# A change to a kernel

A Trainium2 kernel in raw Bass. Each change is traced through the code before it is run; then its result is given, and at the end why.

## The inputs

From the reference program:

~~~python
kernel_name = 'mk_adj_resnorm_d2_adj_r2_696db3'
~~~

The reference program's inputs, by name, type and shape:

~~~text
x: float32 [128, 128, 256]
adj: float32 [128, 128]
L0_gnn_weight: float32 [256, 256]
L0_gnn_bias: float32 [256]
L1_gnn_w3_w: float32 [256, 512]
L1_gnn_w3_b: float32 [256]
L1_gnn_u3_w: float32 [256, 256]
L1_gnn_u3_b: float32 [256]
L1_gnn_w4_w: float32 [256, 512]
L1_gnn_w4_b: float32 [256]
L1_gnn_w5_w: float32 [256, 512]
L1_gnn_w5_b: float32 [256]
L1_gnn_u5_w: float32 [256, 256]
L1_gnn_u5_b: float32 [256]
~~~

## The kernel

This version passes the check below. Parts that the changes do not touch are left out, as marked.

~~~python
from contextlib import ExitStack
import concourse.bass as bass
from concourse import mybir
F32 = mybir.dt.float32
F32R = mybir.dt.float32r
ALU = mybir.AluOpType
ACT = mybir.ActivationFunctionType
P = 128
G = 4
C = 2
Q = 32
BLOCKS = P // Q
STEPS = 3
EPS = 1e-5
def gnn_kernel(nc, x, adj_t, w0, b0, w3_t, w4_t, w5_t, u3_t, u5_t, biases, out):
    B, N, D = x.shape
    assert N == P and D == C * P and B % G == 0
    GROUPS = B // G
    COLS = G * N
    WIDE = C * COLS
    RUN = G * Q
    MOVED = 16 * BLOCKS
    X_RING = 4
    H_RING = 8
    NAT_RING = 8
    FOUR = 4
    ROUND = FOUR * STEPS
    SLOTS = GROUPS * STEPS
    LAST = GROUPS - 1
    def at(s):
        return FOUR * (s // ROUND) + s % FOUR, s % ROUND // FOUR
    def slot_of(g, t):
        return ROUND * (g // FOUR) + FOUR * t + g % FOUR
# ... lines 34 to 39 stand in the diff
    SUM = {g: PRODUCT[g] + 1 for g in LATER}
    MEASURE = {g: PRODUCT[g] + 2 for g in LATER}
    NORM = {g: PRODUCT[g] + 3 for g in LATER}
    BLOCKS_AT = {g: 6 if g == FOUR else NORM[g] for g in LATER}
    def group_at(s, stage, behind=0):
        for g in LATER:
            if stage[g] + behind == s:
                return g
        return None
    def turned_in_a_blocks(g):
# ... lines 50 to 55 stand in the diff
        return [g for g in range(LAST) if output_slot(g) + (offset if g < LATE else last_offset) == s]
    def early_output_at(s, offset):
        return [g for g in output_at(s, offset) if g < LATE]
    SUM_UP = 1
    MEAN, SPREAD, RESULT, STORE = 3, 4, 4, 5
    LAST_RESULT, LAST_STORE = 2, 3
    LATE = GROUPS - FOUR
    END = output_slot(LAST) + LAST_STORE
    MOVES = []
    for s in range(END + 1):
# ... lines 66 to 68 left out
    nth_move = {step: m for m, step in enumerate(MOVES)}
    x_groups = x.rearrange("(n b) m d -> n m b d", b=G)
    out_groups = out.rearrange("(n b) m d -> n m b d", b=G)
    with ExitStack() as ctx:
        def sb(name, shape, dt=F32):
            return ctx.enter_context(nc.sbuf_tensor(name, shape, dt))
        def sem(name):
            return ctx.enter_context(nc.semaphore(name))
        def some(n, make, name, *args):
            return [make(f"{name}_{'abcdefgh'[i]}", *args) for i in range(n)]
        def scratch(name):
# ... lines 80 to 86 stand in the diff
        minus_half, minus_one, eps = sb("minus_half", [P, G]), sb("minus_one", [P, G]), sb("eps", [P, G])
        w0_raw = sb("w0_raw", [P, C, D])
        w0_hi, w0_lo = sb("w0_hi", [P, C, D], F32R), sb("w0_lo", [P, C, D], F32R)
        NAMES = ("w4", "u3", "w5", "w3", "u5")
        gate_hi = {n: sb(f"{n}_hi", [P, C, D], F32R) for n in NAMES}
        gate_lo = {n: sb(f"{n}_lo", [P, C, D], F32R) for n in NAMES}
        x_in = some(X_RING, sb, "x_in", [P, G, D])
        ax_hi, ax_lo = sb("ax_hi", [P, C, COLS], F32R), sb("ax_lo", [P, C, COLS], F32R)
        h0_nat = some(NAT_RING, sb, "h0_nat", [P, BLOCKS, C, RUN])
        h0_blocks = sb("h0_blocks", [P, BLOCKS, C * RUN])
        h_t = some(H_RING, sb, "h_t", [P, BLOCKS, C, RUN])
        h_hi, h_lo = sb("h_hi", [P, C, COLS], F32R), sb("h_lo", [P, C, COLS], F32R)
        h_blocks = some(2, sb, "h_blocks", [P, BLOCKS, C * RUN])
        h_landed = some(2, sb, "h_landed", [P, BLOCKS, C, RUN])
        nat_hi, nat_lo = sb("nat_hi", [P, C, COLS], F32R), sb("nat_lo", [P, C, COLS], F32R)
        a_blocks, a_landed = sb("a_blocks", [P, BLOCKS, C, RUN]), sb("a_landed", [P, BLOCKS, C, RUN])
        a_hi, a_lo = some(2, sb, "a_hi", [P, C, COLS], F32R), some(2, sb, "a_lo", [P, C, COLS], F32R)
        rh = sb("rh", [P, C, COLS])
        rh_hi, rh_lo = sb("rh_hi", [P, C, COLS], F32R), sb("rh_lo", [P, C, COLS], F32R)
        z_sb, hv = sb("z_sb", [P, C, COLS]), sb("hv", [P, C, COLS])
        result = some(2, sb, "result", [P, G, D])
        def as_weights(buffer):
            return buffer[:, :, :].rearrange("p b (k o) -> p (b k) o", o=D)
# ... lines 110 to 112 left out
        def norm_buffers(name):
            return (sb(name + "_sums", [P, G, 6]), sb(name + "_meanvar", [P, G, 2]),
                    sb(name + "_var_eps_sb", [P, G]), sb(name + "_rstd_sb", [P, G]),
                    sb(name + "_mean_rstd", [P, G]), sb(name + "_shift", [P, G]))
        h0_norm, out_norm = norm_buffers("h0"), norm_buffers("out")
        def pass_buffers(name):
            return sb(name + "_total", [P, G]), sb(name + "_neg_mean", [P, G]), sb(name + "_spread", [P, G])
        x_pass, out_pass = pass_buffers("x"), pass_buffers("out")
        to_neg_mean, sixteen = sb("to_neg_mean", [P, G]), sb("sixteen", [P, G])
        h0_scratch, x_scratch = scratch("h0_scratch"), scratch("x_scratch")
        h_scratch, a_scratch = some(2, scratch, "h_scratch"), some(2, scratch, "a_scratch")
        def bank_pair(name):
            return ctx.enter_context(nc.psum_tensor(name, [P, C, COLS], F32))
        ps_r, ps_h, ps_a, ps_l = bank_pair("ps_r"), bank_pair("ps_h"), bank_pair("ps_a"), bank_pair("ps_l")
        first_state = {g: h_t[(g + 2) % H_RING] for g in (LAST - 1, LAST)}
        last_sum = a_blocks[:, :, :, :].rearrange("p j c x -> p (j c x)").rearrange("p (c x) -> p c x", c=C)
        last_result = x_in[LAST % X_RING]
# ... lines 130 to 133 left out
        def by_node(ps):
            return ps[:, :, :].rearrange("p c (b d) -> p (c b) d", d=D)
        def flat(tensor):
            return tensor[:, :, :].rearrange("p c x -> p (c x)")
        def flat_blocks(tensor):
            return tensor[:, :, :, :].rearrange("p j c x -> p (j c x)")
        def by_batch_and_chunk(tensor):
            return tensor[:, :, :].rearrange("p c (r n) -> p (c r) n", n=N)
        def in_batches(h0):
            return h0[:, :, :, :].rearrange("p i c x -> p (i c x)").rearrange("p (b d) -> p b d", d=D)
        def first_banks(g):
# ... lines 145 to 152 stand in the diff
            return tensor[:, :, :].rearrange("p c (j x) -> p c j x", j=BLOCKS)
        def result_rows(g):
            return h0_nat[g % NAT_RING] if g < LAST - 1 else h_landed[nth_move[g, STEPS - 1] % 2]
# ... lines 156 to 161 stand in the diff
        x_eps_added, x_rstd_ready, x_scaled = sem("x_eps_added"), sem("x_rstd_ready"), sem("x_scaled")
        out_summed, out_centred, out_spread_ready = sem("out_summed"), sem("out_centred"), sem("out_spread_ready")
        out_eps_added, out_rstd_ready, out_scaled = sem("out_eps_added"), sem("out_rstd_ready"), sem("out_scaled")
        half_biased = sem("half_biased")
        x_blocks_ready, x_written, x_moved = sem("x_blocks_ready"), sem("x_written"), sem("x_moved")
        xt_hi_ready, xt_lo_ready, xw_done = sem("xt_hi_ready"), sem("xt_lo_ready"), sem("xw_done")
        xw_hi_ready, xw_lo_ready = sem("xw_hi_ready"), sem("xw_lo_ready")
        x_loaded, out_stored = some(X_RING, sem, "x_loaded"), some(2, sem, "out_stored")
        h0_written, h0_moved = sem("h0_written"), sem("h0_moved")
        h0_again = {g: sem(f"h0_again_{g}") for g in (LAST - 1, LAST)}
# ... lines 172 to 175 left out
        w0_hi_ready, w0_ready = sem("w0_hi_ready"), sem("w0_ready")
# ... lines 177 to 180 left out
        ax_done, y_done, a_done = sem("ax_done"), sem("y_done"), sem("a_done")
        u_done, r_done, z_done, h_done = sem("u_done"), sem("r_done"), sem("z_done"), sem("h_done")
        ax_hi_ready, nat_hi_ready, h_hi_ready = sem("ax_hi_ready"), sem("nat_hi_ready"), sem("h_hi_ready")
# ... lines 184 to 186 left out
        ax_lo_ready, nat_lo_ready, h_lo_ready = sem("ax_lo_ready"), sem("nat_lo_ready"), sem("h_lo_ready")
# ... lines 188 to 199 left out
        x_biased = sem("x_biased")
# ... lines 201 to 205 left out
        def _(sp):
            def weights(w):
                return w.rearrange("(c p) o -> p c o", p=P)
            def load_gate(name, w):
                sp.dma_start(w_raw[name] if name in w_raw else u_raw[name], weights(w)).then_inc(gate_in[name], 16)
            def load(g):
                if g >= X_RING:
                    sp.wait_ge(h0_ready, g - X_RING + 1)
                sp.dma_start(x_in[g % X_RING][:, :, :], x_groups[g]).then_inc(x_loaded[g % X_RING], 16)
            def to_dram(dst, blocks, written):
                sp.dma_start(dst, blocks).then_inc(written, 16)
            def to_quadrants(landed, src, moved):
                by_target = src.rearrange("(i q) j e -> j q i e", q=Q)
                for to in range(BLOCKS):
                    sp.dma_start(landed[to * Q:(to + 1) * Q].rearrange("q i c x -> q i (c x)"),
                                 by_target[to]).then_inc(moved, 16)
            def write_a(s):
                n = s - FOUR
                half = n % 2
                sp.wait_ge(a_blocks_ready, n + 1)
                if n >= 2:
                    sp.wait_ge(a_moved[half], (n // 2) * MOVED)
                to_dram(a_scratch[half], a_blocks[:, :, :, :].rearrange("p j c x -> p j (c x)"), a_written[half])
            def read_a(s):
                n = s - FOUR
                half = n % 2
                sp.wait_ge(a_written[half], (n // 2 + 1) * 16)
                sp.wait_ge(a_lo_ready, s)
                to_quadrants(a_landed[:, :, :, :], a_scratch[half], a_moved[half])
            def write_h(m):
                half = m % 2
                sp.wait_ge(h_blocks_ready, m + 1)
                if m >= 2:
                    sp.wait_ge(h_moved[half], (m // 2) * MOVED)
                to_dram(h_scratch[half], h_blocks[half][:, :, :], h_written[half])
            def read_h(m):
                half = m % 2
                sp.wait_ge(h_written[half], (m // 2 + 1) * 16)
                if m >= 2:
                    g, t = MOVES[m - 2]
                    if t < STEPS - 1:
                        sp.wait_ge(nat_lo_ready, slot_of(g, t + 1) - FOUR + 1)
                    else:
                        sp.wait_ge(res_added, g + 1)
                to_quadrants(h_landed[half][:, :, :, :], h_scratch[half], h_moved[half])
            def write_h0(g):
                sp.wait_ge(h0_blocks_ready, g + 1)
                if g >= 1:
                    sp.wait_ge(h0_moved, g * MOVED)
                if g - 1 in h0_again:
                    sp.wait_ge(h0_again[g - 1], MOVED)
                to_dram(h0_scratch, h0_blocks[:, :, :], h0_written)
            def read_h0(g):
                sp.wait_ge(h0_written, (g + 1) * 16)
                if g >= H_RING:
                    sp.wait_ge(h_blocks_ready, nth_move[g - H_RING, STEPS - 1] + 1)
                to_quadrants(h_t[g % H_RING][:, :, :, :], h0_scratch, h0_moved)
            def read_h0_again(g):
                sp.wait_ge(h_blocks_ready, nth_move[g + 2 - H_RING, STEPS - 1] + 1)
                to_quadrants(first_state[g][:, :, :, :], h0_scratch, h0_again[g])
            def write_x(g):
                n = g - FOUR
                sp.wait_ge(x_blocks_ready, n + 1)
                if n >= 1:
                    sp.wait_ge(x_moved, n * MOVED)
                to_dram(x_scratch, flat_blocks(a_blocks).rearrange("p (i x) -> p i x", i=BLOCKS)
                        if turned_in_a_blocks(g) else h0_blocks[:, :, :], x_written)
            def read_x(g):
                sp.wait_ge(x_written, (g - FOUR + 1) * 16)
                if g >= H_RING:
                    sp.wait_ge(h_blocks_ready, nth_move[g - H_RING, STEPS - 1] + 1)
                to_quadrants(h_t[g % H_RING][:, :, :, :], x_scratch, x_moved)
            def store_last():
                for half, done in ((slice(0, G // 2), last_half), (slice(G // 2, G), last_out)):
                    sp.wait_ge(done, 1)
                    sp.dma_start(out_groups[LAST][:, half, :], last_result[:, half, :]).then_inc(last_stored, 16)
            def store(g):
                sp.wait_ge(out_ready, g + 1)
                sp.dma_start(out_groups[g], result[g % 2][:, :, :]).then_inc(out_stored[g % 2], 16)
# ... lines 285 to 291 stand in the diff
            load(3)
            load_gate("u3", u3_t)
            load_gate("w5", w5_t)
            load_gate("w3", w3_t)
            load_gate("u5", u5_t)
            sp.dma_start(bias_in[:, :, :], biases).then_inc(gate_bias_in, 16)
            write_h0(0)
            read_h0(0)
            load(4)
            load(5)
# ... lines 302 to 330 left out
            sp.wait_ge(out_stored[0], 16 * (GROUPS // 2))
            sp.wait_ge(out_stored[1], 16 * (GROUPS // 2 - 1))
            sp.wait_ge(last_stored, 32)
        @block.tensor
        def _(pe):
            def split_product(psum, name, hi, lo, start, stop, signal=None, wait=None, outputs=range(C)):
                w_hi, w_lo = gate_hi[name], gate_lo[name]
                for o in outputs:
                    for n, (w, v) in enumerate(((w_hi, hi), (w_lo, hi), (w_hi, lo))):
                        for c in range(C):
                            if wait is not None and o == 0:
                                wait(n, c)
                            mm = pe.matmul(psum[:, o, :], w[:, c, o * P:(o + 1) * P], v[:, c, :],
                                           start=start and n == 0 and c == 0, stop=stop and n == 2 and c == C - 1,
                                           skip_group_check=True)
                    if signal is not None:
# ... lines 347 to 363 stand in the diff
                                       adjt[:, :], start=True, stop=True)
# ... lines 365 to 375 stand in the diff
                mm.then_inc(y_done, 1)
            def first_product(g):
                pe.wait_ge(y_added, after(g - 1))
                pe.wait_ge(xt_lo_ready, g - FOUR + 1)
                hi, lo = by_batch_and_chunk(ax_hi), by_batch_and_chunk(ax_lo)
                for b in range(G):
                    for c in range(C):
                        for n, (v, w) in enumerate(((hi, w0_hi), (hi, w0_lo), (lo, w0_hi))):
                            mm = pe.matmul(by_node(ps_l)[:, b, :], v[:, b * C + c, :], w[:, c, :],
                                           start=n == 0 and c == 0, stop=n == 2 and c == C - 1,
                                           skip_group_check=True)
                mm.then_inc(xw_done, 1)
            def graph_of_product(g):
                pe.wait_ge(xw_lo_ready, g - FOUR + 1)
                for half in range(C):
                    for k, (w, v) in enumerate(((adj_hi, ax_hi), (adj_lo, ax_hi), (adj_hi, ax_lo))):
                        mm = pe.matmul(ps_l[:, half, :], w[:, :], v[:, half, :], start=k == 0, stop=k == 2,
                                       skip_group_check=True)
                mm.then_inc(y_done, 1)
            def graph_by_features(g):
                pe.wait_ge(h0_ready, g + 1)
                if g == 0:
                    pe.wait_ge(y_added, after(0))
# ... lines 399 to 401 left out
                for c in range(C):
                    for b in range(G):
                        mm = pe.matmul(ps_a[:, c, :].rearrange("p (j b e) -> p j b e", b=G, e=Q)[:, :, b, :],
# ... lines 405 to 407 left out
            def graph(s):
                n = s - FOUR
                if n < 0:
                    graph_by_features(s)
                    return
                pe.wait_ge(nat_hi_ready, n + 1)
                if n >= 1:
                    pe.wait_ge(a_blocks_ready, n)
                else:
                    pe.wait_ge(a_lo_ready, FOUR)
                for c in range(C):
                    for k, (w, v) in enumerate(((adj_hi, nat_hi), (adj_lo, nat_hi), (adj_hi, nat_lo))):
                        if c == 0 and k == 2:
                            pe.wait_ge(nat_lo_ready, n + 1)
                        mm = pe.matmul(ps_a[:, c, :], w[:, :], v[:, c, :], start=k == 0, stop=k == 2,
                                       skip_group_check=True)
                mm.then_inc(a_done, 1)
            def state_product(s):
# ... lines 426 to 430 left out
                if s == 0:
                    split_product(ps_r, "u3", h_hi, h_lo, False, True, r_done, h_parts)
                    return
                pe.wait_ge(z_ready, 2 * s)
                split_product(ps_r, "u3", h_hi, h_lo, True, False, None, h_parts, range(0, C - 1))
                split_product(ps_r, "u3", h_hi, h_lo, True, False, u_done, None, range(C - 1, C))
            def r_product(s):
# ... lines 438 to 443 left out
                if s == 0:
                    pe.wait_ge(gates_ready, 1)
                    split_product(ps_r, "w4", a_hi[half], a_lo[half], True, False, None, a_parts)
                else:
                    split_product(ps_r, "w4", a_hi[half], a_lo[half], False, True, r_done, a_parts)
            def candidate_product(s):
                half = s % 2
                if s == 0:
                    pe.wait_ge(gates_ready, 3)
                    pe.wait_ge(y_added, after(2))
                else:
                    pe.wait_ge(hv_ready, 2 * s)
                split_product(ps_h, "w5", a_hi[half], a_lo[half], True, False)
            def gates(s):
# ... lines 458 to 460 left out
                for o in range(C):
                    pe.wait_ge(r_ready, 2 * s + o + 1)
                    split_product(ps_r, "w3", a_hi[half], a_lo[half], False, True, z_done, None, range(o, o + 1))
                def rh_parts(k, c):
                    if k == 0:
                        pe.wait_ge(rh_hi_ready, 2 * s + c + 1)
                    if k == 2:
                        pe.wait_ge(rh_lo_ready, 2 * s + c + 1)
                if s == 0:
                    pe.wait_ge(gates_ready, 5)
                split_product(ps_h, "u5", rh_hi, rh_lo, False, True, h_done, rh_parts)
            def first_layer(s):
                if (g := group_at(s, PRODUCT)) is not None:
                    first_product(g)
# ... lines 475 to 493 stand in the diff
            pe.wait_ge(gates_ready, 2)
            state_product(0)
            graph(1)
            candidate_product(0)
            gates(0)
            for s in range(1, SLOTS):
                if s + 1 < SLOTS:
                    if s + 1 == FOUR:
                        pe.wait_ge(adj_ready, 1)
                    graph(s + 1)
# ... lines 504 to 506 left out
                candidate_product(s)
                gates(s)
            pe.wait_ge(ident_ready, 1)
            for c in range(C):
                pe.wait_ge(last_ready, c + 1)
                for b in range(G):
                    tr = pe.transpose(by_node(ps_l)[:, b, c * P:(c + 1) * P], last_sum[:, c, b * N:(b + 1) * N],
                                      ident[:, :])
            tr.then_inc(last_t_done, 1)
        @block.scalar
# ... lines 517 to 533 stand in the diff
                copy(by_batch_and_chunk(ax_hi).rearrange("p r (j e) -> p j r e", e=Q),
                     h_t[g % H_RING][:, :, :, :].rearrange("p j c (b e) -> p j (c b) e", e=Q)).then_inc(xt_hi_ready, 1)
            def product_high(g):
                act.wait_ge(xw_done, g - FOUR + 1)
                copy(flat(ax_hi), flat(ps_l)).then_inc(xw_hi_ready, 1)
            def result_batch(g, b):
                return result[g % 2][:, b, :].rearrange("p (c i f) -> p c i f", c=C, f=Q)
            def totals(rows, into, ready):
                for b in range(G):
                    total = act.activation(rows(b), rows(b), ACT.Identity, accum_out=into[:, b:b + 1])
                total.then_inc(ready, 1)
            def spreads(rows, squares, neg_mean, into, ready):
                for b in range(G):
                    spread = act.activation(squares(b), rows(b), ACT.Square, bias=neg_mean[:, b:b + 1],
                                            scale=1.0 / 16, accum_out=into[:, b:b + 1])
                spread.then_inc(ready, 1)
            def first_totals(g):
                act.wait_ge(y_added, after(g))
                totals(lambda b: x_in[g % X_RING][:, b, :], x_pass[0], x_summed)
            def first_spreads(g):
# ... lines 554 to 558 left out
                spreads(lambda b: x_in[g % X_RING][:, b, :], lambda b: in_batches(h0_nat[g % NAT_RING])[:, b, :], x_pass[1], x_pass[2], x_spread_ready)
# ... lines 560 to 567 left out
            def first_norm(g):
# ... lines 569 to 572 left out
                _, _, _, rstd, _, shift = h0_norm
                for b in range(G):
                    if g < FOUR:
                        nm = act.activation(in_batches(h0_nat[FOUR + g])[:, b, :], x_in[g % X_RING][:, b, :],
                                            ACT.Identity, bias=shift[:, b:b + 1], scale=rstd[:, b:b + 1])
                    else:
                        nm = act.activation(rows_of(h0_nat[g % NAT_RING], b),
                                            x_in[g % X_RING][:, b, :].rearrange("p (c i f) -> p c i f", c=C, f=Q),
# ... lines 581 to 583 left out
            def first_rows(g):
                act.wait_ge(h0_ready, g + 1)
                for b in range(G):
                    cp = copy(rows_of(h0_nat[g], b), in_batches(h0_nat[FOUR + g])[:, b, :].rearrange(
                        "p (c i f) -> p c i f", c=C, f=Q))
                cp.then_inc(rows_ready, 1)
            def result_norm(g):
# ... lines 591 to 593 left out
                _, _, _, rstd, _, shift = out_norm
# ... lines 595 to 599 left out
            def last_norm():
                act.wait_ge(last_shift, 1)
                _, _, _, rstd, _, shift = h0_norm
                for b in range(G // 2, G):
                    nm = act.activation(last_result[:, b, :], by_node(ps_l)[:, b, :],
                                        ACT.Identity, bias=shift[:, b:b + 1], scale=rstd[:, b:b + 1])
                nm.then_inc(last_out, 1)
            def node_high(s):
# ... lines 608 to 610 left out
                else:
                    act.wait_ge(y_done, after(FOUR - 1))
# ... lines 613 to 619 left out
                copy(flat(nat_hi), flat_blocks(src)).then_inc(nat_hi_ready, 1)
            def state_high(s):
# ... lines 622 to 624 left out
                elif s > 1:
# ... lines 626 to 630 left out
                copy(in_quadrants(h_hi), chunks_first(h_t[g % H_RING])).then_inc(h_hi_ready, 1)
            def graph_high(s):
# ... lines 633 to 635 left out
                if n < 0:
                    act.wait_ge(a_done, s + 1)
                    copy(a_hi[half][:, :, :], ps_a[:, :, :]).then_inc(a_hi_ready, 1)
                else:
                    act.wait_ge(a_moved[n % 2], (n // 2 + 1) * MOVED)
                    copy(in_quadrants(a_hi[half]), chunks_first(a_landed)).then_inc(a_hi_ready, 1)
            def gate_high(name):
                copy(gate_hi[name][:, :, :], gate_raw[name]).then_inc(gates_hi_ready, 1)
            def reset_gate(s):
                for c in range(C):
                    act.wait_ge(r_done, 2 * s + c + 1)
                    act.activation(rh[:, c, :], ps_r[:, c, :], ACT.Sigmoid, bias=bias_r[:, c:c + 1]).then_inc(r_ready, 1)
            def reset_high(s):
                for c in range(C):
                    act.wait_ge(rh_ready, 2 * s + c + 1)
                    copy(rh_hi[:, c, :], rh[:, c, :]).then_inc(rh_hi_ready, 1)
            def update_gate(s):
                if s >= 1:
                    act.wait_ge(h_ready, s)
                for c in range(C):
                    act.wait_ge(z_done, 2 * s + c + 1)
                    act.activation(z_sb[:, c, :], ps_r[:, c, :], ACT.Sigmoid, bias=bias_z[:, c:c + 1]).then_inc(z_ready, 1)
            def candidate(s, c):
# ... lines 659 to 669 stand in the diff
            act.wait_ge(gate_sum["w4"], 1)
            gate_high("w4")
            act.wait_ge(gate_in["u3"], 16)
            gate_high("u3")
            act.wait_ge(adj_in, 16)
            copy(adj_hi[:, :], adjt[:, :]).then_inc(adj_hi_ready, 1)
            graph_high(0)
            first_graph_high(3)
            state_high(0)
            first_norm(1)
# ... lines 680 to 734 left out
        def _(dve):
            def low_part(dst, full, hi):
                return dve.tensor_tensor(dst, full, hi.bitcast(F32), ALU.subtract)
            def statistics(norm, rows, measured, aggregated, g, consumed, batches=range(G)):
                sums, meanvar = norm[0], norm[1]
                for b in batches:
                    st = dve.bn_stats(sums[:, b, :], rows(b))
                st.then_inc(measured, 1)
                if g >= 1:
                    dve.wait_ge(consumed, g)
                dve.wait_ge(measured, g + 1)
# ... lines 746 to 773 stand in the diff
                earlier = [k for k in LATER if k < g and turned_in_a_blocks(k) == turned_in_a_blocks(g)]
                if earlier:
                    dve.wait_ge(x_written, (earlier[-1] - FOUR + 1) * 16)
                if not turned_in_a_blocks(g):
                    dve.wait_ge(h0_written, 16 * (FOUR + len([k for k in LATER if BLOCKS_AT[k] < TURN[g]])))
                dve.transpose(into.rearrange("p (i r e) -> p r i e", i=BLOCKS, e=Q),
                              x_in[g % X_RING][:, :, :].rearrange("p b (c i f) -> p (b c) i f", c=C, f=Q)
                              ).then_inc(x_blocks_ready, 1)
            def turned_low(g):
                dve.wait_ge(xt_hi_ready, g - FOUR + 1)
                parts = (by_batch_and_chunk(t).rearrange("p r (j e) -> p j r e", e=Q) for t in (ax_lo, ax_hi))
                lo, hi = parts
                low_part(lo, h_t[g % H_RING][:, :, :, :].rearrange("p j c (b e) -> p j (c b) e", e=Q),
                         hi).then_inc(xt_lo_ready, 1)
            def product_low(g):
                dve.wait_ge(xw_hi_ready, g - FOUR + 1)
                low_part(flat(ax_lo), flat(ps_l), flat(ax_hi)).then_inc(xw_lo_ready, 1)
            def first_sum(g):
                rows = x_in[g % X_RING]
                dve.wait_ge(y_done, after(g))
                dve.wait_ge(x_biased, g + 1)
                dve.tensor_tensor(rows[:, :, :], by_node(first_banks(g)), rows[:, :, :], ALU.add).then_inc(y_added, 1)
                if g < FOUR:
                    dve.wait_ge(y_added, after(g))
# ... lines 798 to 814 left out
            def residual(g):
# ... lines 816 to 820 left out
                if g < LAST - 1:
                    dve.tensor_tensor(rows[:, :, :, :], rows[:, :, :, :], h_landed[m % 2][:, :, :, :],
                                      ALU.add).then_inc(res_added, 1)
# ... lines 824 to 836 left out
            def graph_blocks(s):
# ... lines 838 to 843 left out
                tr = dve.transpose(flat_blocks(a_blocks).rearrange("p (x e) -> p x e", e=Q),
                                   flat(ps_a).rearrange("p (x f) -> p x f", f=Q))
                tr.then_inc(a_blocks_ready, 1)
            def node_low(s):
# ... lines 848 to 850 left out
                low_part(flat(nat_lo), flat_blocks(src), flat(nat_hi)).then_inc(nat_lo_ready, 1)
            def state_low(s):
                dve.wait_ge(h_hi_ready, s + 1)
                low_part(in_quadrants(h_lo), chunks_first(h_t[at(s)[0] % H_RING]),
                         in_quadrants(h_hi)).then_inc(h_lo_ready, 1)
            def graph_low(s):
                half = s % 2
                dve.wait_ge(a_hi_ready, s + 1)
                if s < FOUR:
                    low_part(a_lo[half][:, :, :], ps_a[:, :, :], a_hi[half][:, :, :]).then_inc(a_lo_ready, 1)
                else:
                    low_part(in_quadrants(a_lo[half]), chunks_first(a_landed),
                             in_quadrants(a_hi[half])).then_inc(a_lo_ready, 1)
            def reset(s):
# ... lines 865 to 869 left out
                for c in range(C):
                    dve.wait_ge(rh_hi_ready, 2 * s + c + 1)
                    low_part(rh_lo[:, c, :], rh[:, c, :], rh_hi[:, c, :]).then_inc(rh_lo_ready, 1)
            def update(s):
# ... lines 874 to 880 left out
                if at(s) == (LAST - 1, STEPS - 1):
                    dve.wait_ge(with_first, 1)
                    dve.tensor_tensor(state, in_quadrants(hv), chunks_first(first_state[LAST - 1]),
                                      ALU.add).then_inc(h_ready, 1)
                else:
                    dve.tensor_tensor(state, in_quadrants(hv), state, ALU.add).then_inc(h_ready, 1)
# ... lines 887 to 905 left out
            def last_update():
# ... lines 907 to 914 left out
                dve.tensor_tensor(batches_first(0), quadrants_first(hv, 0),
                                  first_state[LAST][:, :, 0, :].rearrange("p j (b e) -> p j b e", e=Q),
                                  ALU.add).then_inc(last_ready, 1)
# ... lines 918 to 920 left out
                dve.tensor_tensor(batches_first(1), quadrants_first(hv, 1), quadrants_first(rh, 1),
                                  ALU.add).then_inc(last_ready, 1)
            def last_statistics():
                sums, meanvar, _, rstd, _, _ = h0_norm
                dve.wait_ge(last_t_done, 1)
                for b in range(G):
                    st = dve.bn_stats(sums[:, b, :], by_node(ps_l)[:, b, :])
                st.then_inc(last_stats, 1)
                dve.wait_ge(last_stats, 1)
                for b in range(G):
                    mv = dve.bn_aggr(meanvar[:, b, :], sums[:, b, :])
                mv.then_inc(last_var, 1)
                dve.wait_ge(last_var, 1)
                dve.wait_ge(last_rstd, 1)
                for b in range(G // 2):
                    nm = dve.tensor_scalar(last_result[:, b, :], by_node(ps_l)[:, b, :], meanvar[:, b, 0:1],
                                           rstd[:, b:b + 1], ALU.subtract, ALU.mult)
                nm.then_inc(last_half, 1)
# ... lines 939 to 955 stand in the diff
            gate_low("w5")
            gate_low("w3")
            gate_low("u5")
            dve.wait_ge(gate_bias_in, 16)
            dve.tensor_tensor(bias_z[:, :], bias_in[:, 0, :], bias_in[:, 3, :], ALU.add)
            dve.tensor_tensor(bias_r[:, :], bias_in[:, 1, :], bias_in[:, 3, :], ALU.add)
            dve.tensor_tensor(bias_h[:, :], bias_in[:, 2, :], bias_in[:, 4, :], ALU.add).then_inc(biases_ready, 1)
            first_blocks(1)
            for s in range(END + 1):
                if FOUR <= s + 1 < SLOTS:
# ... lines 966 to 968 left out
                elif 1 <= s < SLOTS:
# ... lines 970 to 978 left out
                if s == 0:
                    graph_low(1)
                    first_sum(3)
                    state_low(1)
                elif s + 1 < SLOTS:
                    state_low(s + 1)
                    graph_low(s + 1)
                if s in (0, 1):
                    first_blocks(s + 2)
                if s == 1:
                    dve.wait_ge(adj_hi_ready, 1)
                    low_part(adj_lo[:, :], adjt[:, :], adj_hi[:, :]).then_inc(adj_ready, 1)
# ... lines 991 to 1000 left out
                for g in output_at(s, SUM_UP):
                    residual(g)
                if s == SLOTS - 1:
                    last_prepare()
                if s == SLOTS:
                    last_statistics()
        @block.gpsimd
        def _(pool):
            pool.memset(ident[:, :], 0.0).then_inc(idle_ready, 1)
            pool.memset(minus_half[:, :], -0.5)
# ... lines 1011 to 1022 stand in the diff
                rows = x_in[g % X_RING]
                pool.wait_ge(x_blocks_ready, g - FOUR + 1)
                for half, (produced, done) in enumerate(((a_done, s + 2), (h_ready, s))):
                    pool.wait_ge(produced, done)
                    b = slice(half * G // 2, (half + 1) * G // 2)
                    add = pool.tensor_tensor(rows[:, b, :], rows[:, b, :],
                                             bias_row[:, :].unsqueeze(1).to_broadcast([P, G // 2, D]), ALU.add)
                    add.then_inc(half_biased if half == 0 else x_biased, 1)
            def centre(buffers, n, summed, centred):
                total, neg_mean, _ = buffers
                pool.wait_ge(summed, n + 1)
                pool.tensor_tensor(neg_mean[:, :], total[:, :], to_neg_mean[:, :], ALU.mult).then_inc(centred, 1)
            def scale_of_passes(norm, buffers, n, spread_ready, eps_added, rstd_ready, scaled, shift_ready):
                _, _, var_eps, rstd, mean_rstd, shift = norm
                _, neg_mean, spread = buffers
                pool.wait_ge(spread_ready, n + 1)
                pool.tensor_tensor(var_eps[:, :], spread[:, :], eps[:, :], ALU.add).then_inc(eps_added, 1)
# ... lines 1040 to 1045 left out
            def scale_and_shift(norm, g, var_ready, eps_added, rstd_ready, mean_ready, shift_ready, used, earlier):
                _, meanvar, var_eps, rstd, mean_rstd, shift = norm
# ... lines 1048 to 1050 left out
                pool.tensor_tensor(var_eps[:, :], meanvar[:, :, 1], eps[:, :], ALU.add).then_inc(eps_added, 1)
# ... lines 1052 to 1056 left out
                pool.tensor_tensor(shift[:, :], mean_rstd[:, :], minus_one[:, :], ALU.mult).then_inc(shift_ready, 1)
            def first_scale(g):
                scale_and_shift(h0_norm, g, h0_var, h0_var_eps, h0_rstd, h0_mean, h0_shift, h0_ready, g)
            def add_first_state(g):
                pool.wait_ge(h_ready, slot_of(g, STEPS - 2) + 1)
                pool.wait_ge(h0_again[g], MOVED)
                pool.tensor_tensor(first_state[g][:, :, :, :], first_state[g][:, :, :, :], h_t[g % H_RING][:, :, :, :],
                                   ALU.add).then_inc(with_first, 1)
            def add_halves(name):
                pool.wait_ge(gate_in[name], 16)
# ... lines 1067 to 1074 stand in the diff
            first_scale(1)
            add_bias(3)
            add_halves("w3")
            pool.wait_ge(gate_sum["w4"], 1)
            pool.wait_ge(gate_sum["w3"], 1)
            pool.tensor_tensor(gate_raw["w3"], gate_raw["w3"], gate_raw["w4"], ALU.subtract).then_inc(gate_sum["w3"], 1)
            first_scale(2)
            first_scale(3)
            pool.wait_ge(ax_done, 1)
            pool.affine_select(out=ident[:, :], in_=ident[:, :], compare_op=ALU.not_equal, fill=1.0, base=0,
# ... lines 1085 to 1105 left out
def kernel(x, adj, L0_gnn_weight, L0_gnn_bias, L1_gnn_w3_w, L1_gnn_w3_b, L1_gnn_u3_w, L1_gnn_u3_b, L1_gnn_w4_w,
# ... lines 1107 to 1113 left out
    arrays = {
# ... lines 1115 to 1117 left out
        "b0": np.ascontiguousarray(L0_gnn_bias).reshape(1, -1),
# ... lines 1119 to 1131 left out
~~~

## The check

Each version is built for the chip and then run in the instruction-level simulator with its race detector on. The run must end, and the outputs must be finite and agree with the reference within bounds. A version can fail by a data race, a semaphore race, a deadlock, NaN or inf, wrong values, a read of memory that it has not written, or a refusal by the build. The simulator fills memory that was never written with NaN and refuses most reads of bytes that still belong to an earlier tile.

## Change 1, to the kernel above

~~~diff
--- before.py
+++ after.py
@@ -34,6 +34,7 @@
     def output_slot(g):
         return slot_of(g, STEPS - 1) + 1 + (0 if g >= GROUPS - FOUR else 2 * (g % FOUR))
     LATER = range(FOUR, GROUPS)
+    WHOLE, HALVES = (slice(0, COLS),), (slice(0, COLS // 2), slice(COLS // 2, COLS))
     FIRST_PRODUCTS = {FOUR: 2, FOUR + 1: 4, FOUR + 2: 6}
     TURN = {g: g - FOUR if g < FOUR + 2 else STEPS * g - 16 for g in LATER}
     PRODUCT = {g: FIRST_PRODUCTS[g] if g in FIRST_PRODUCTS else STEPS * g - 12 for g in LATER}
@@ -50,6 +51,8 @@
         return g < FOUR + 2
     def after(g):
         return g + 2
+    def summed(g):
+        return G if g == 0 else g + G + 1
     def output_at(s, offset):
         return [g for g in range(LAST) if output_slot(g) + offset == s]
     def result_at(s, offset, last_offset):
@@ -80,7 +83,7 @@
             return nc.dram_tensor(name, [P, BLOCKS, C * RUN], F32, kind="Internal").ap()
         adjt = sb("adjt", [P, N])
         adj_hi, adj_lo = sb("adj_hi", [P, N], F32R), sb("adj_lo", [P, N], F32R)
-        bias_row = sb("bias_row", [P, D])
+        bias_row, bias_one, ones = sb("bias_row", [P, D]), sb("bias_one", [1, D]), sb("ones", [1, P])
         bias_in = sb("bias_in", [P, 5, C])
         bias_z, bias_r, bias_h = sb("bias_z", [P, C]), sb("bias_r", [P, C]), sb("bias_h", [P, C])
         ident = sb("ident", [P, P])
@@ -145,8 +148,10 @@
             return (ps_a, ps_l, ps_h, ps_l)[g] if g < FOUR else ps_l
         def first_parts(g):
             return (nat_hi, nat_lo) if g in (1, 3) else (ax_hi, ax_lo)
-        def halves_of(banks):
-            return banks[:, :, :].rearrange("p h (c x) -> p h c x", c=C)
+        def batch_bank(b):
+            return (ps_h, ps_r)[b // C][:, b % C, 0:C * N].rearrange("p (c n) -> p c n", c=C)
+        def half_bank(half):
+            return ps_l[:, half, :].rearrange("p (c x) -> p c x", c=C)
         def chunks_first(tensor):
             return tensor[:, :, :, :].rearrange("p j c x -> p c j x")
         def in_quadrants(tensor):
@@ -156,6 +161,7 @@
         def rows_of(tensor, b):
             return tensor[:, :, :, b * Q:(b + 1) * Q].rearrange("p i c f -> p c i f")
         adj_in, w0_in, bias_in_s, gate_bias_in = sem("adj_in"), sem("w0_in"), sem("bias_in_s"), sem("gate_bias_in")
+        bias_spread, bias_ready, ones_ready = sem("bias_spread"), sem("bias_ready"), sem("ones_ready")
         gate_in = {n: sem(n + "_in") for n in NAMES}
         x_half = sem("x_half")
         x_summed, x_centred, x_spread_ready = sem("x_summed"), sem("x_centred"), sem("x_spread_ready")
@@ -285,7 +291,6 @@
             sp.dma_start(x_in[0][:, 0:G // 2, :], x_groups[0][:, 0:G // 2, :]).then_inc(x_half, 16)
             sp.dma_start(w0_raw[:, :, :], weights(w0)).then_inc(w0_in, 16)
             sp.dma_start(x_in[0][:, G // 2:G, :], x_groups[0][:, G // 2:G, :]).then_inc(x_loaded[0], 16)
-            sp.dma_start(bias_row[:, :], b0.to_broadcast([P, D])).then_inc(bias_in_s, 16)
             load(1)
             load(2)
             load_gate("w4", w4_t)
@@ -347,17 +352,20 @@
                         mm.then_inc(signal, 1)
             def first_graph(g, batches=range(G)):
                 banks = first_banks(g)
-                if (g, 0) == (0, batches[0]):
+                if g == 0 and batches[-1] < G // 2:
                     pe.wait_ge(x_half, 16)
                 else:
                     pe.wait_ge(x_loaded[g % X_RING], (g // X_RING + 1) * 16)
+                if g == 1:
+                    pe.wait_ge(bias_ready, 1)
                 if g == FOUR - 1:
                     pe.wait_ge(y_added, after(1))
                 for c in range(C):
                     for b in batches:
                         if g == 0:
-                            half, b2 = divmod(b, G // 2)
-                            into = halves_of(banks)[:, half, c, b2 * N:(b2 + 1) * N]
+                            into = batch_bank(b)[:, c, :]
+                        elif g == 1:
+                            into = half_bank(b // C)[:, c, b % C * N:(b % C + 1) * N]
                         else:
                             into = banks[:, c, b * N:(b + 1) * N]
                         mm = pe.matmul(into, x_in[g % X_RING][:, b, c * P:(c + 1) * P],
@@ -365,11 +373,20 @@
                 mm.then_inc(ax_done, 1)
             def first_weights(g, batches=range(G)):
                 banks, (hi, lo) = first_banks(g), first_parts(g)
-                pe.wait_ge(ax_lo_ready, after(g) if batches[-1] == G - 1 else 1)
                 for b in batches:
+                    if g == 0:
+                        pe.wait_ge(ax_lo_ready, b + 1)
+                    elif g == 1 and b in (0, G // 2):
+                        pe.wait_ge(ax_lo_ready, G + 1 + b // (G // 2))
+                    elif b == 0:
+                        pe.wait_ge(ax_lo_ready, summed(g))
                     for c in range(C):
                         cols = slice(b * N, (b + 1) * N)
-                        for n, (v, w) in enumerate(((hi, w0_hi), (hi, w0_lo), (lo, w0_hi))):
+                        if g == 0 and c == 0 and b == 0:
+                            pe.wait_ge(w0_hi_ready, 1)
+                        for n, (v, w) in enumerate(((hi, w0_hi), (lo, w0_hi), (hi, w0_lo))):
+                            if g == 0 and c == 0 and b == 0 and n == 2:
+                                pe.wait_ge(w0_ready, 1)
                             mm = pe.matmul(by_node(banks)[:, b, :], v[:, c, cols], w[:, c, :],
                                            start=n == 0 and c == 0, stop=n == 2 and c == C - 1,
                                            skip_group_check=True)
@@ -475,19 +492,22 @@
                 if (g := group_at(s, SUM)) is not None:
                     graph_of_product(g)
             pe.wait_ge(idle_ready, 1)
-            for _ in range(10):
-                pe.matmul(ps_r[:, 0, 0:P], ident[:, :], ident[:, :], start=True, stop=True)
+            for _ in range(7):
+                pe.matmul(ps_a[:, 0, 0:P], ident[:, :], ident[:, :], start=True, stop=True)
             pe.wait_ge(adj_in, 16)
-            first_graph(0, range(G // 2))
-            first_graph(0, range(G // 2, G))
-            pe.wait_ge(w0_ready, 1)
+            for b in range(G):
+                first_graph(0, range(b, b + 1))
+            pe.wait_ge(bias_in_s, 16)
+            pe.wait_ge(ones_ready, 1)
+            pe.matmul(ps_l[:, 0, 0:D], ones[:, :], bias_one[:, :], start=True, stop=True).then_inc(bias_spread, 1)
             first_weights(0, range(G // 2))
             first_weights(0, range(G // 2, G))
-            first_graph(1)
+            first_graph(1, range(G // 2))
+            first_graph(1, range(G // 2, G))
             first_graph(2)
             first_weights(1)
+            graph(0)
             first_weights(2)
-            graph(0)
             first_graph(3)
             r_product(0)
             first_weights(3)
@@ -517,17 +537,19 @@
         def _(act):
             def copy(dst, src):
                 return act.activation(dst, src, ACT.Copy)
-            def first_half_high():
-                act.wait_ge(ax_done, 1)
-                copy(ax_hi[:, :, 0:COLS // 2], halves_of(ps_a)[:, 0]).then_inc(ax_hi_ready, 1)
-                act.wait_ge(ax_done, 2)
-                copy(ax_hi[:, :, COLS // 2:COLS], halves_of(ps_a)[:, 1]).then_inc(ax_hi_ready, 1)
+            def first_batch_high(b):
+                act.wait_ge(ax_done, b + 1)
+                copy(ax_hi[:, :, b * N:(b + 1) * N], batch_bank(b)).then_inc(ax_hi_ready, 1)
             def first_graph_high(g):
                 hi, _ = first_parts(g)
-                act.wait_ge(ax_done, after(g))
                 if g >= 2:
                     act.wait_ge(y_done, after(g - 2))
-                copy(hi[:, :, :], first_banks(g)[:, :, :]).then_inc(ax_hi_ready, 1)
+                for n, cols in enumerate(HALVES if g == 1 else WHOLE):
+                    act.wait_ge(ax_done, G + 1 + n if g == 1 else summed(g))
+                    copy(hi[:, :, cols], half_bank(n) if g == 1 else first_banks(g)[:, :, :]).then_inc(ax_hi_ready, 1)
+            def bias_rows():
+                act.wait_ge(bias_spread, 1)
+                copy(bias_row[:, :], ps_l[:, 0, 0:D]).then_inc(bias_ready, 1)
             def turned_high(g):
                 act.wait_ge(y_done, after(g - 1))
                 act.wait_ge(x_moved, (g - FOUR + 1) * MOVED)
@@ -659,11 +681,15 @@
                 act.wait_ge(h_done, 2 * s + c + 1)
                 act.activation(hv[:, c, :], ps_h[:, c, :], ACT.Tanh, bias=bias_h[:, c:c + 1]).then_inc(hv_ready, 1)
             act.dma_start(adjt[:, :], adj_t).then_inc(adj_in, 16)
+            act.dma_start(bias_one[:, :], b0).then_inc(bias_in_s, 16)
             act.wait_ge(idle_ready, 1)
             act.activation(hv[:, 0, 0:1], ident[:, 0:1], ACT.Sigmoid)
+            first_batch_high(0)
             act.wait_ge(w0_in, 16)
             copy(w0_hi[:, :, :], w0_raw[:, :, :]).then_inc(w0_hi_ready, 1)
-            first_half_high()
+            for b in range(1, G):
+                first_batch_high(b)
+            bias_rows()
             first_graph_high(1)
             first_graph_high(2)
             first_norm(0)
@@ -746,28 +772,31 @@
                 for b in range(G):
                     mv = dve.bn_aggr(meanvar[:, b, :], sums[:, b, :])
                 mv.then_inc(aggregated, 1)
-            def first_half_low():
-                for n, cols in enumerate((slice(0, COLS // 2), slice(COLS // 2, COLS))):
-                    dve.wait_ge(ax_hi_ready, n + 1)
-                    low_part(ax_lo[:, :, cols], halves_of(ps_a)[:, n], ax_hi[:, :, cols]).then_inc(ax_lo_ready, 1)
+            def first_batch_low(b):
+                cols = slice(b * N, (b + 1) * N)
+                dve.wait_ge(ax_hi_ready, b + 1)
+                low_part(ax_lo[:, :, cols], batch_bank(b), ax_hi[:, :, cols]).then_inc(ax_lo_ready, 1)
             def first_half_sum():
                 rows, half = x_in[0], G // 2
                 dve.wait_ge(y_done, 1)
-                dve.wait_ge(x_biased, 1)
+                dve.wait_ge(half_biased, 1)
                 dve.tensor_tensor(rows[:, 0:half, :], by_node(ps_a)[:, 0:half, :], rows[:, 0:half, :],
                                   ALU.add).then_inc(y_added, 1)
                 dve.wait_ge(y_added, 1)
                 for b in range(half):
                     dve.bn_stats(h0_norm[0][:, b, :], rows[:, b, :])
                 dve.wait_ge(y_done, 2)
+                dve.wait_ge(x_biased, 1)
                 dve.tensor_tensor(rows[:, half:G, :], by_node(ps_a)[:, half:G, :], rows[:, half:G, :],
                                   ALU.add).then_inc(y_added, 1)
                 dve.wait_ge(y_added, 2)
                 statistics(h0_norm, lambda b: rows[:, b, :], h0_stats, h0_var, 0, h0_shift, range(half, G))
             def first_graph_low(g):
                 hi, lo = first_parts(g)
-                dve.wait_ge(ax_hi_ready, after(g))
-                low_part(lo[:, :, :], first_banks(g)[:, :, :], hi[:, :, :]).then_inc(ax_lo_ready, 1)
+                for n, cols in enumerate(HALVES if g == 1 else WHOLE):
+                    dve.wait_ge(ax_hi_ready, G + 1 + n if g == 1 else summed(g))
+                    low_part(lo[:, :, cols], half_bank(n) if g == 1 else first_banks(g)[:, :, :],
+                             hi[:, :, cols]).then_inc(ax_lo_ready, 1)
             def turn(g):
                 dve.wait_ge(x_loaded[g % X_RING], (g // X_RING + 1) * 16)
                 into = flat_blocks(a_blocks) if turned_in_a_blocks(g) else h0_blocks[:, :, :].rearrange("p i x -> p (i x)")
@@ -939,17 +968,19 @@
             def gate_low(name):
                 dve.wait_ge(gates_hi_ready, NAMES.index(name) + 1)
                 low_part(gate_lo[name][:, :, :], gate_raw[name], gate_hi[name][:, :, :]).then_inc(gates_ready, 1)
+            first_batch_low(0)
             dve.wait_ge(w0_hi_ready, 1)
             low_part(w0_lo[:, :, :], w0_raw[:, :, :], w0_hi[:, :, :]).then_inc(w0_ready, 1)
-            first_half_low()
+            for b in range(1, G):
+                first_batch_low(b)
             first_half_sum()
             first_graph_low(1)
             first_graph_low(2)
             first_blocks(0)
             gate_low("w4")
             first_sum(1)
+            graph_low(0)
             gate_low("u3")
-            graph_low(0)
             first_graph_low(3)
             state_low(0)
             first_sum(2)
@@ -1011,12 +1042,18 @@
             pool.memset(minus_one[:, :], -1.0)
             pool.memset(to_neg_mean[:, :], -1.0 / (16 * D))
             pool.memset(sixteen[:, :], 16.0)
+            pool.memset(ones[:, :], 1.0).then_inc(ones_ready, 1)
             pool.memset(eps[:, :], EPS).then_inc(norm_constants, 1)
             pool.wait_ge(norm_constants, 1)
             def add_bias(g):
-                pool.wait_ge(ax_done, after(g))
+                pool.wait_ge(ax_done, summed(g))
                 if g == 0:
-                    pool.wait_ge(bias_in_s, 16)
+                    pool.wait_ge(bias_ready, 1)
+                    for half, done in ((slice(0, G // 2), half_biased), (slice(G // 2, G), x_biased)):
+                        pool.tensor_tensor(x_in[0][:, half, :], x_in[0][:, half, :],
+                                           bias_row[:, :].unsqueeze(1).to_broadcast([P, G // 2, D]),
+                                           ALU.add).then_inc(done, 1)
+                    return
                 pool.tensor_tensor(x_in[g % X_RING][:, :, :], x_in[g % X_RING][:, :, :],
                                    bias_row[:, :].unsqueeze(1).to_broadcast([P, G, D]), ALU.add).then_inc(x_biased, 1)
             def add_bias_in_halves(g, s):
@@ -1067,8 +1104,8 @@
                 w = w_raw[name]
                 pool.tensor_tensor(w[:, 0:C, :], w[:, 0:C, :], w[:, C:2 * C, :], ALU.add).then_inc(gate_sum[name], 1)
             add_bias(0)
+            first_scale(0)
             add_halves("w4")
-            first_scale(0)
             add_bias(1)
             add_bias(2)
             add_halves("w5")
~~~

### Trace

1. The diff, in order:
- Adds `WHOLE`/`HALVES`, and `summed(g)`: 4 for g=0, then 6, 7, 8.
- Adds SBUF tensors `bias_one` [1,256] and `ones` [1,128].
- Replaces `halves_of` with `batch_bank(b)` (ps_h/ps_r, one bank per batch) and `half_bank` (ps_l, one bank per pair).
- Adds semaphores `bias_spread`, `bias_ready`, `ones_ready`.
- Removes SP's broadcast load of `bias_row`.
- PE: per-batch first graph for group 0, split graph for group 1, new waits and term order in `first_weights`, warm-up moved to ps_a, a bias matmul into ps_l, and `graph(0)` ahead of `first_weights(2)`.
- ACT: `first_batch_high`, `bias_rows`, and the `bias_one` DMA.
- DVE: `first_batch_low`, a `half_biased` wait, and `graph_low(0)` ahead of `gate_low("u3")`.
- Pool: `ones` memset, split `add_bias(0)`, and `first_scale(0)` moved up.

2. Space, in bytes per partition. The 4096-byte units are x_in 4, ax 2, h0_nat 8, h0_blocks 1, h_t 8, h 2, h_blocks 2, h_landed 2, nat 2, a_blocks/a_landed 2, a_hi/a_lo 4, rh 1, rh parts 2, z_sb/hv 2, result 2. That is 44, or 180224. Gates add 20480 and w0 adds 6144, giving 206848. adjt and its parts, `bias_row` and `ident` add 3072, giving 209920. Small tensors: 40+24+48+384+96+32 = 624, giving 210544. The new pair adds 1536, giving 212080. Rounding each small tensor up to 32 bytes adds about 400, giving 212480. About 208 KiB, about 212,800 bytes, is usable, so the total fits by roughly 300 bytes. Lines 110 to 112 and 130 to 133 are left out; `gate_raw` seems to be made of views through `as_weights`. Thin, but no overflow is shown.

3. Do the `ax_done` counts agree? PE calls: group 0 four times (1..4), group 1 twice (5, 6), group 2 (7), group 3 (8). ACT waits b+1, then `G + 1 + n` = 5, 6, then 7, 8. Its `ax_hi_ready` increments follow the same numbers. DVE waits the same and `ax_lo_ready` gives 1..8. `first_weights(1)` waits 5 at b=0 and 6 at b=2; groups 2 and 3 wait 7 and 8. `y_done` still gets 1, 2 from group 0, so `after(1)` = 3 holds.

4. Group 0 banks. b=0,1 use ps_h banks 0,1; b=2,3 use ps_r banks 0,1. `0:C * N` is 256 columns, viewed [P,2,128], matching `ax_hi[:, :, b*N:(b+1)*N]`. ACT reads bank b after `ax_done` b+1 while PE writes another bank. DVE reads only after `ax_hi_ready` b+1, so ACT and DVE do not meet in a bank. Can `first_graph(2)` overwrite ps_h too soon? PE has passed `pe.wait_ge(ax_lo_ready, b + 1)` up to 4 in `first_weights(0)`. That wait also covers ps_r before `r_product(0)`.

5. Input waits. b=0,1 wait `x_half`; b=2,3 wait `x_loaded[0]` at 16. Each covers the half it reads. Warm-ups write ps_a, which group 0's weight product then overwrites on the same engine; the Trainium skill's tensor-engine page says matmuls start and complete in program order.

6. Weight product 0. b=0 needs ax_lo 1 and `w0_hi_ready`; the third term waits `w0_ready` before `w0_lo` is read. Starting at n=0,c=0 and stopping at n=2,c=1 survives the swap. Batches 0,1 fill ps_a bank 0 and 2,3 fill bank 1, so DVE's sum of the first half after `y_done` 1 touches bank 0 while PE is in bank 1. Adjacent groups in one bank run one after another, so clearing written bits loses no open partial.

7. Bias rows. Both operands are fp32: `ones` [1,128] stationary, `bias_one` [1,256] moving, output [128,256] in ps_l bank 0. `ones_ready` and `bias_in_s` guard the reads; Pool and the ACT-issued DMA write those bytes in full. K=1 with weight one returns the bias. ACT copies after `bias_spread`. Does group 1 overwrite bank 0 early? `if g == 1: pe.wait_ge(bias_ready, 1)` orders it. The removed SP load fed only `bias_row`, whose Pool readers now start after `pool.wait_ge(bias_ready, 1)`.

8. Group 1 halves. `half_bank(0)` holds batches 0,1 for both chunks in bank 0; columns 0:256 of nat_hi/nat_lo match. `first_weights(1)` b=0,1 overwrites bank 0 after ax_lo 5, when ACT and DVE have finished with it; b=2 waits 6 before bank 1. A reader of bank 1 may still be active during bank 0 writes, but that is another bank.

9. Pool's bias for group 0 waits `ax_done` 4, so PE has finished reading `x_in[0]`, and the loads are covered through PE's waits. The first half raises `half_biased`, the second `x_biased` to 1; DVE waits each before its half. `add_bias(1)` makes `x_biased` 2, as `first_sum(1)` wants. `half_biased` is later raised by `add_bias_in_halves`; no printed line waits on it elsewhere, and omitted lines cannot be judged. The single new wait is for 1. Could a later increment meet it first? The later ones come after `add_bias(0)` on Pool and behind DVE progress.

10. Moved `graph(0)`. PE now waits `h0_ready` 1 and `y_added` 2 before `first_weights(2)`. ACT's `first_norm(0)` follows `first_graph_high(2)`, needing ax_done 7 and y_done 2, both already issued by PE. The shift comes from Pool `first_scale(0)`, fed by DVE `first_half_sum`, which needs only `add_bias(0)` and y_done 2. No cycle. Moving `first_scale(0)` ahead of `add_halves("w4")` leaves nothing for it to wait on behind itself. ps_a is free because y_added 2 follows both DVE sums.

11. Moved `graph_low(0)`. It waits on `graph_high(0)`, which follows `gate_high("w4")`, `gate_high("u3")` and the adjacency copy on ACT; w4 needs Pool's sum, u3 a load. None needs DVE's `gate_low("u3")`. PE `first_graph(3)` needs y_added 3 from `first_sum(1)`, still ahead of it. `gates_ready` keeps its order w4, u3. For group 3, ACT's overwrite of nat_hi waits y_done 3, and DVE's nat_lo write follows through `ax_hi_ready` 8.

12. `pool.wait_ge(ax_done, 1)` before the `ident` select still follows all seven warm-ups. ACT's read of `ident` precedes its `bias_rows`, which Pool waited for. The name `summed` is shadowed only inside `centre`, by its parameter.

13. Nothing printed fails. The riskiest new access is the group 1 write into ps_l bank 0 over the bias rows, closed by `pe.wait_ge(bias_ready, 1)`. What remains is the narrow space margin and the omitted lines. The forecast is a pass.

Verdict before the run: it passes the check (chance of passing: 85 in 100).

### Result

The version passed the check. It also gave the right result on a Trainium2 chip.

## Why change 1 passed

A near version failed with a data race:

~~~text
PsumBankConflict: PSUM bank conflict (core 0): DVE READ(ps_l) and the earlier Activation READ(ps_l) both use PSUM bank 6, partitions 0-31, and nothing orders them: the earlier instruction is Activation instruction #11 and engine DVE is only synchronized with Activation instructions through #10.
Prior Instruction I-11304 : ACT Activation out=[dt.float32r@nat_hi_set+256:[[1024, 128], [512, 2], [1, 256]]] in=[dt.float32@ps_l_set+256:[[1024, 128], [512, 2], [1, 256]], 0, 1, 0] func=ActivationFunctionType.Copy  update:S[ax_hi_ready]++1
[cut]
~~~

From that version to this one (the hunks that bear on the fault; 2 others are left out):

~~~diff
--- before.py
+++ after.py
@@ -153,4 +151,6 @@
         def batch_bank(b):
             return (ps_h, ps_r)[b // C][:, b % C, 0:C * N].rearrange("p (c n) -> p c n", c=C)
+        def half_bank(half):
+            return ps_l[:, half, :].rearrange("p (c x) -> p c x", c=C)
         def chunks_first(tensor):
             return tensor[:, :, :, :].rearrange("p j c x -> p c j x")
@@ -365,4 +365,6 @@
                         if g == 0:
                             into = batch_bank(b)[:, c, :]
+                        elif g == 1:
+                            into = half_bank(b // C)[:, c, b % C * N:(b % C + 1) * N]
                         else:
                             into = banks[:, c, b * N:(b + 1) * N]
@@ -501,5 +503,6 @@
             first_weights(0, range(G // 2))
             first_weights(0, range(G // 2, G))
-            first_graph(1)
+            first_graph(1, range(G // 2))
+            first_graph(1, range(G // 2, G))
             first_graph(2)
             first_weights(1)
@@ -540,9 +543,9 @@
             def first_graph_high(g):
                 hi, _ = first_parts(g)
-                act.wait_ge(ax_done, summed(g))
                 if g >= 2:
                     act.wait_ge(y_done, after(g - 2))
-                for cols in (HALVES if g == 1 else WHOLE):
-                    copy(hi[:, :, cols], first_banks(g)[:, :, cols]).then_inc(ax_hi_ready, 1)
+                for n, cols in enumerate(HALVES if g == 1 else WHOLE):
+                    act.wait_ge(ax_done, G + 1 + n if g == 1 else summed(g))
+                    copy(hi[:, :, cols], half_bank(n) if g == 1 else first_banks(g)[:, :, :]).then_inc(ax_hi_ready, 1)
             def bias_rows():
                 act.wait_ge(bias_spread, 1)
@@ -792,6 +795,7 @@
                 hi, lo = first_parts(g)
                 for n, cols in enumerate(HALVES if g == 1 else WHOLE):
-                    dve.wait_ge(ax_hi_ready, split(0) + 1 + n if g == 1 else split(g))
-                    low_part(lo[:, :, cols], first_banks(g)[:, :, cols], hi[:, :, cols]).then_inc(ax_lo_ready, 1)
+                    dve.wait_ge(ax_hi_ready, G + 1 + n if g == 1 else summed(g))
+                    low_part(lo[:, :, cols], half_bank(n) if g == 1 else first_banks(g)[:, :, :],
+                             hi[:, :, cols]).then_inc(ax_lo_ready, 1)
             def turn(g):
                 dve.wait_ge(x_loaded[g % X_RING], (g // X_RING + 1) * 16)
~~~

The easiest place to break is group 1's split in ps_l. ACT copies half 1 while DVE subtracts half 0, and DVE's wait `G + 1 + n` orders it only behind ACT's copy of the same half.

In the near version both engines read `first_banks(g)[:, :, cols]`. Chunks lay one per bank, so each 256-column half crossed both banks of ps_l. The message prints ACT's second-half read as `ps_l_set+256:[[1024, 128], [512, 2], [1, 256]]`: two runs 512 apart, one per bank. DVE was synchronized only through #10, likely the first-half copy; its own read is likely the first-half `low_part`. Both touch bank 6.

The passing version stores each batch pair in its own bank: `into = half_bank(b // C)[:, c, b % C * N:(b % C + 1) * N]`. ACT and DVE read `half_bank(n)`. ACT in half 1 and DVE in half 0 are then in different banks, and within one half DVE waits for ACT.

The message supplies the rule that unordered reads of one bank conflict. The Trainium skill's PSUM page agrees: ScalarE and VectorE reads of one bank and quadrant collide, even at disjoint columns. The near version on a chip: not run.

The trace in hindsight. The forecast was right. Step 8 decides group 1: it places batches 0,1 in bank 0 and the second pair in bank 1. It checks PE's overwrites, but never sets ACT's read of half 1 against DVE's read of half 0. Step 4 makes that argument for group 0 only, and step 13 names the bias rows as the riskiest access. So the risk shown by the near run was closed only partly.

The 212080 bytes and about 400 of rounding recount correctly; the successful build settles the space doubt. Steps 2, 9 and 13 leaned on left-out lines. The pass and the correct chip result settle those doubts for the inputs that were run.

To carry over. When a PSUM evacuation shared by ScalarE and VectorE is split into pieces with a semaphore step each, check which banks each piece spans. Reads at disjoint columns of one bank still need an order, or the layout must give each piece its own bank.
